# A change to a kernel

A Trainium2 kernel in raw Bass. Each change is traced through the code before it is run; then its result is given, and at the end why.

## The inputs

From the reference program:

~~~python
kernel_name = 'mk_vit_tower_d2_tok_img768_r4_1c9512'
~~~

The reference program's inputs, by name, type and shape:

~~~text
x: float32 [16, 3, 96, 96]
L0_tok_W_proj: float32 [192, 768]
L0_tok_b_proj: float32 [192]
L0_attn_gamma: float32 [192]
L0_attn_beta: float32 [192]
L0_attn_w_qkv: float32 [192, 2304]
L0_attn_w_out: float32 [768, 192]
L0_attn_b_out: float32 [192]
L0_ffn_w_in: float32 [1024, 192]
L0_ffn_g_in: float32 [192]
L0_ffn_w_out: float32 [192, 512]
L0_ffn_g_out: float32 [512]
L1_attn_qkv_weight: float32 [576, 192]
L1_attn_q_bias: float32 [192]
L1_attn_v_bias: float32 [192]
L1_attn_proj_weight: float32 [192, 192]
L1_attn_proj_bias: float32 [192]
L1_attn_ttt_lr_weight: float32 [12, 1, 192]
L1_attn_ttt_lr_bias: float32 [12, 1]
L1_attn_ttt_norm_weight: float32 [12, 16]
L1_attn_ttt_norm_bias: float32 [12, 16]
L1_attn_W1: float32 [12, 16, 16]
L1_attn_b1: float32 [12, 1, 16]
L1_ffn_gate_w: float32 [8, 192]
L1_ffn_w13: float32 [8, 1024, 192]
L1_ffn_w2: float32 [8, 192, 512]
L1_ffn_norm_w: float32 [8, 192]
~~~

## The kernel

This version passes the check below. Parts that the changes do not touch are left out, as marked.

~~~python
import math
from contextlib import ExitStack
import numpy as np
import concourse.bass as bass
from concourse import mybir
F32, F16, U32 = mybir.dt.float32, mybir.dt.float16, mybir.dt.uint32
ALU, ACT, AX = mybir.AluOpType, mybir.ActivationFunctionType, mybir.AxisListType
B, NP, D = 16, 36, 192
T = B * NP
CPP = 768
KC = CPP // 128
NT = -(-T // 128)
# ... lines 13 to 21 left out
E, CAP = 8, int(math.ceil(1.25 * 2 * T / 8))
SH = CAP // 2
LATE = (E - 3, E - 2, E - 1)
SLOTS = (E - len(LATE)) * CAP
# ... lines 26 to 39 left out
def tower(nc, d, out):
    ctx = ExitStack()
    with ctx:
# ... lines 43 to 52 left out
        arenaK = sb("arena_k", [128, K_W + WQKV_W])
# ... lines 54 to 124 left out
        ohT = carve(at, len(LATE), 2, T, rows=SH, dt=F16)
# ... lines 126 to 130 left out
        yp2 = [carve(at, 2, 2, D, rows=SH, dt=F16) for _ in LATE]
# ... lines 132 to 195 left out
        cws, cwx = sb("cws", [SH, len(LATE), 2]), sb("cwx", [SH, len(LATE), 2, 2])
# ... lines 197 to 217 left out
        negated = sem("expert_hi_negated")
# ... lines 219 to 237 left out
        ring = [0, list(range(8))]
        def plan(*key, at=None):
            if at is None:
                at = ring[1][ring[0] % len(ring[1])]
                ring[0] += 1
            use[key] = (at, count[at])
            count[at] += 1
# ... lines 245 to 258 left out
                plan("PV", s - 4)
            if 0 <= s - 3 < PAIRS:
                plan("PT", s - 3, 0)
                plan("PT", s - 3, 1)
            if s < 3:
                for hp in (2 * s, 2 * s + 1):
                    plan("k", hp, 1)
                    plan("q", hp, 1)
            if s + 1 < PAIRS:
                plan("S", s + 1)
            if s >= PAIRS + 1:
                plan("wo", s - PAIRS - 1)
        for i in range(3, NT):
            plan("wo", i)
        IDLE = ring[1][ring[0] % 8]
        idle_from = count[IDLE]
        ring = [0, [b for b in range(8) if b != IDLE]]
        FFN_ORDER = [("xiT", 0), ("xiT", 1), ("xiT", 2), ("gate", 0), ("gate", 1), ("xiT", 3), ("xiT", 4)] + [
            ("gate", i) for i in range(2, NT)]
        for key, i in FFN_ORDER:
            plan(key, i)
            if key == "gate":
                plan("up", i)
        plan("wz")
        for i in range(NT):
            plan("yiT", i)
            plan("down", i)
        for i in range(NT):
            plan("x1T", i)
        for n in range(2):
            for key in ("B", "A"):
                for t in range(3 * n, 3 * n + 3):
                    plan(key, t)
            if n == 0:
                for j in range(2):
                    for m in range(2):
                        plan("Q", j, m)
        for n in range(2):
            for t in range(3 * n, 3 * n + 4):
                if t < 3 * n + 3:
                    plan("gW", t, 0)
                    plan("gW", t, 1)
                if t >= 3 * n + 1:
                    plan("Z", t - 1)
            plan("var", n)
        for n in range(2):
            for j in range(2):
                plan("R", n, j)
        for i in range(NT):
            plan("proj", i)
        plan("logits")
        for i in range(NT):
            plan("x2T", i)
        plan("pos")
        plan("z", 0)
        plan("tok")
        for s in range(E + 1):
            if s == 1:
                ring = [0, list(range(8))]
            if s < E:
# ... lines 319 to 332 stand in the diff
            plan("acc", b, at=others[b])
        def at_bank(*key):
            return bank[use[key][0]]
        def claim(eng, *key):
            b, n = use[key]
            if n:
                eng.wait_ge(free[b], n)
            return bank[b]
        def wait_full(eng, *key):
            b, n = use[key]
            eng.wait_ge(full[b], n + 1)
            return bank[b]
        def wait_evac(eng, *key):
            b, n = use[key]
            eng.wait_ge(free[b], n + 1)
        def fills(ins, *key):
            ins.then_inc(full[use[key][0]], 1)
        def frees(ins, *key):
            ins.then_inc(free[use[key][0]], 1)
        class Steps:
            def __init__(self, eng, s):
                self.eng, self.s, self.n = eng, s, 0
            def do(self, ins):
                ins.then_inc(self.s, 1)
                self.n += 1
            def settle(self):
                if self.n:
                    self.eng.wait_ge(self.s, self.n)
            def then(self, ins):
                self.do(ins)
                self.settle()
        def expert_high(pool, e):
            if e == 0:
                wait_full(pool, "PV", PAIRS - 1)
            if e == E - 1:
                wait_full(pool, "proj", NT - 1)
            nc.gpsimd.dma_start(w13p[e][:, 0], d["w13"][:, e]).then_inc(expert_loaded[e], 16)
            nc.gpsimd.dma_start(w2p[e][:, 0], d["w2"][:, e]).then_inc(expert_loaded[e], 16)
        def negate_high(act, e):
            act.wait_ge(expert_loaded[e], 32)
            nc.scalar.activation(w13p[e][:, 1], w13p[e][:, 0], ACT.Copy, scale=-1.0).then_inc(negated, 1)
            nc.scalar.activation(w2p[e][:, 1], w2p[e][:, 0], ACT.Copy, scale=-1.0).then_inc(negated, 1)
        def expert_low(pool, e):
            pool.wait_ge(negated, 2 * e + 2)
            nc.gpsimd.dma_start(w13p[e][:, 1], d["w13"][:, e], accum_op=ALU.add).then_inc(expert_loaded[e], 16)
            nc.gpsimd.dma_start(w2p[e][:, 1], d["w2"][:, e], accum_op=ALU.add).then_inc(expert_loaded[e], 16)
        block = ctx.enter_context(nc.Block())
        @block.sync
        def _(sp):
            def load(dst, name, src=None):
                sp.dma_start(dst, d[name] if src is None else src).then_inc(loaded(name), 16)
            for k in range(KC):
                sp.dma_start(xraw[:, k, :], d["xT"][:, k, :]).then_inc(loaded(f"x{k}"), 16)
                sp.dma_start(wpraw[:, k, :], d["wpT"][:, k, :]).then_inc(loaded(f"x{k}"), 16)
            load(rows[:], "rows", d["rows"].partition_broadcast(128))
            load(idf[:], "idf")
            load(cols[:], "cols")
            load(idh[:], "idh")
            for name, o in (("wv", 2 * AH * AD), ("wk", AH * AD), ("wq", 0)):
                load(wqkvraw[:, :, o:o + AH * AD], name, d["wqkv"][:, :, o:o + AH * AD])
# ... lines 393 to 422 left out
            for e in range(E):
                if e not in LATE:
# ... lines 425 to 433 left out
        def _(pe):
# ... lines 435 to 540 left out
            def keep_awake(n):
                for _ in range(n):
                    mm(bank[IDLE][:, :], idh[:, :], tri[:, 0:1].broadcast_to([128, 512]), start=True, stop=True)
            pe.wait_ge(free[IDLE], idle_from)
            pe.wait_ge(loaded("tri"), 16)
            keep_awake(20)
# ... lines 547 to 563 left out
            for key, i in FFN_ORDER:
                (xi_transposed if key == "xiT" else gate_up)(i)
                if (key, i) == ("xiT", 2):
                    keep_awake(3)
# ... lines 568 to 575 left out
            for i in range(NT):
                r = rows_of(i)
                if i == 0:
                    keep_awake(10)
# ... lines 580 to 585 left out
                keep_awake(3)
                wait_evac(pe, "yiT", i)
                bk = claim(pe, "down", i)
                for m in range(4):
                    ins = mm(bk[0:r, 0:D], yiT[:, i % 2, m, 0:r], w2q[:, m, :], start=m == 0, stop=m == 3)
                fills(ins, "down", i)
                keep_awake(8 if i == 3 else 4)
            for i in range(NT):
                x_transposed("x1T", 1, (i,))
                keep_awake(2)
# ... lines 596 to 646 left out
            for n in range(2):
                keep_awake(18 if n == 0 else 20)
                for t in range(3 * n, 3 * n + 4):
                    if t < 3 * n + 3:
                        weight_gradient(t)
                        keep_awake(2)
# ... lines 653 to 660 left out
            for n in range(2):
                keep_awake(0 if n == 0 else 4)
# ... lines 663 to 670 left out
            keep_awake(4)
# ... lines 672 to 688 left out
            for i in range(NT):
                x_transposed("x2T", 2, (i,))
                keep_awake(2)
# ... lines 692 to 694 left out
            keep_awake(10)
# ... lines 696 to 704 left out
            keep_awake(8)
            def rows_transposed(e):
# ... lines 707 to 712 left out
                if e not in LATE:
# ... lines 714 to 734 left out
                            r = rows_of(i)
                            ins = mm(bk[0:SH, E * s:E * s + E], ohc[0:r, x, i, SH * s:SH * s + SH], tok16[0:r, x, i, :],
                                     start=x == 0 and i == 0, stop=x == 1 and i == NT - 1)
                fills(ins, "tok")
            def slot_weights(e):
                n = LATE.index(e)
                pe.wait_ge(oh_done, 2 + n)
                pe.wait_ge(cw_done, 1)
                bk = at_bank("z", e)
                for s in range(2):
                    for i in range(NT):
                        r = rows_of(i)
                        ins = mm(bk[0:SH, 2 * CAP + 2 * s:2 * CAP + 2 * s + 2], oh[0:r, (n + 1) % 2, i, SH * s:SH * s + SH],
                                 cwp[0:r, i, e, :], start=i == 0, stop=i == NT - 1)
                fills(ins, "z", e)
                for c in range(2):
                    bk = claim(pe, "posb", e, c)
                    for i in ((0, 1, 2), (3, 4))[c]:
                        r = rows_of(i)
                        o = 128 * (i - 3 * c)
                        ins = mm(bk[0:SH, o:o + r], pos16[0:r, i, e:e + 1].broadcast_to([r, SH]), idh[0:r, 0:r],
                                 start=True, stop=True)
                    fills(ins, "posb", e, c)
            def up_gate(e):
                wait_evac(pe, "z", e)
                pe.wait_ge(expert_loaded[e], 64)
                for rnd in range(2):
                    for key, o in (("g", 0), ("u", FH)):
                        bk = claim(pe, key, e, rnd)
                        for m in range(2):
                            f = o + 128 * (2 * rnd + m)
                            n = 0
                            for wx, zx in ((0, 0), (0, 1), (1, 0)):
                                for j in range(2):
                                    ins = mm(bk[:, CAP * m:CAP * m + CAP], w13p[e][:, wx, j, f:f + 128], zp2[e % 2][:, zx, j, :],
                                             start=n == 0, stop=n == 5)
                                    n += 1
                        fills(ins, key, e, rnd)
            def down(e):
                pe.wait_ge(act_lo, e + 1)
                bk = claim(pe, "y", e)
                for s in range(2):
                    n = 0
                    for m in range(4):
                        for wx, ax in ((0, 0), (0, 1), (1, 0)):
                            ins = mm(bk[0:SH, D * s:D * s + D], actp2[e % 2][:, ax, m, SH * s:SH * s + SH], w2p[e][:, wx, m, :],
                                     start=n == 0, stop=n == 11)
                            n += 1
                fills(ins, "y", e)
            def combine(e):
                pe.wait_ge(yp_done, LATE.index(e) + 1)
                pe.wait_ge(oht_done, LATE.index(e) + 1)
                for i in range(NT):
                    r = rows_of(i)
                    for s in range(2):
                        for x in range(2):
                            ins = mm(at_bank("acc", i // 2)[0:r, D * (i % 2):D * (i % 2) + D], ohT[:, LATE.index(e), s, 128 * i:128 * i + r],
                                     yp2[LATE.index(e)][:, x, s, :], start=False,
                                     stop=e == E - 1 and s == 1 and x == 1 and (i % 2 == 1 or i == NT - 1))
                    if e == E - 1 and (i % 2 == 1 or i == NT - 1):
# ... lines 795 to 811 stand in the diff
                r, n = (128, 2 * D) if b < 2 else (T - 512, D)
                mm(bk[0:r, 0:n], tri[:, 0:1].broadcast_to([128, r]), tri[:, 0:1].broadcast_to([128, n]), start=True, stop=False)
            for e in LATE:
                combine(e)
        @block.vector
        def _(dve):
            st_ = Steps(dve, dve_s)
            v = nc.vector
            def stats(i, A, c, second=None):
                r = rows_of(i)
                st_.then(v.bn_stats(st[0:r, i, :], h[0:r, i, :]))
                st_.then(v.bn_aggr(mv[0:r, i, :], st[0:r, i, :]))
                if second:
                    st_.do(v.tensor_scalar(arg[0:r, NT + i:NT + i + 1], mv[0:r, i, 1:2], *second, ALU.mult, ALU.add))
                v.tensor_scalar(arg[0:r, i:i + 1], mv[0:r, i, 1:2], A, c, ALU.mult, ALU.add).then_inc(ln_arg, 1)
            def normalise(n, i, last=True):
                r = rows_of(i)
                dve.wait_ge(ln_pow, n)
                ins = v.tensor_scalar(xc[0:r, i, :], h[0:r, i, :], mv[0:r, i, 0:1], rs[0:r, i:i + 1], ALU.subtract, ALU.mult)
                if last:
                    ins.then_inc(ln_x, 1)
                return ins
            for k in range(KC):
                dve.wait_ge(x_hi, 2 * k + 2)
                v.tensor_tensor(xpT[:, 1, k, :], xraw[:, k, :], xpT[:, 0, k, :], ALU.subtract).then_inc(x_lo, 1)
                v.tensor_tensor(wp16[:, 1, k, :], wpraw[:, k, :], wp16[:, 0, k, :], ALU.subtract).then_inc(x_lo, 1)
            dve.wait_ge(loaded("rows"), 16)
            for i in range(NT):
                r = rows_of(i)
                bk = wait_full(dve, "embed", i)
                frees(v.tensor_tensor(h[0:r, i, :], bk[0:r, 0:D], row("b_proj", r), ALU.add), "embed", i)
                wait_evac(dve, "embed", i)
                stats(i, 1.0 + 1e-5, 1e-10)
                if i >= 1:
                    normalise(i, i - 1)
            normalise(NT, NT - 1)
            dve.wait_ge(wv_hi, 1)
            v.tensor_tensor(wqkv[:, 1, :, 1536:], wqkvraw[:, :, 1536:], wqkv[:, 0, :, 1536:], ALU.subtract).then_inc(wv_lo, 1)
            for i in range(NT):
                r = rows_of(i)
                dve.wait_ge(xn_hi, i + 1)
                v.tensor_tensor(x16[:, 1, :, 128 * i:128 * i + r], xnT[:, :, 128 * i:128 * i + r],
                                x16[:, 0, :, 128 * i:128 * i + r], ALU.subtract).then_inc(xn_lo, 1)
            for n in range(2):
                dve.wait_ge(wqk_hi, n + 1)
                o = slice(768 - 768 * n, 1536 - 768 * n)
                v.tensor_tensor(wqkv[:, 1, :, o], wqkvraw[:, :, o], wqkv[:, 0, :, o], ALU.subtract).then_inc(wqk_lo, 1)
            dve.wait_ge(loaded("w_in"), 16)
            dve.wait_ge(loaded("w_out2"), 16)
            v.tensor_reduce(wsum[0:HF, 0:1], stage13[:, :, :], AX.XY, ALU.add, apply_absolute_value=True).then_inc(wq_part, 1)
            v.tensor_reduce(wsum[:, 1:2], stage2[:, :, :], AX.XY, ALU.add, apply_absolute_value=True).then_inc(wq_part, 1)
            for i in range(NT):
                r = rows_of(i)
                for c in range(2):
                    bk = wait_full(dve, "v", i, c)
                    dve.wait_ge(v_hi, 2 * i + c + 1)
                    frees(v.tensor_tensor(v_sb[0:r, i, 6 * c:6 * c + 6, :, 1], bk[0:r, 0:384].rearrange("p (h c) -> p h c", h=6),
                                          v_sb[0:r, i, 6 * c:6 * c + 6, :, 0], ALU.subtract), "v", i, c)
            bk = wait_full(dve, "wmean")
            st_.do(v.tensor_scalar(mw[:, 0:1], bk[:, 0:1], 1.0 / (2 * FH * D), 1e-5, ALU.mult, ALU.max))
# ... lines 872 to 999 left out
            for s in range(NT + 4):
# ... lines 1001 to 1031 left out
                if 0 <= s - 4:
                    i, r = s - 4, rows_of(s - 4)
                    bk = wait_full(dve, "down", i)
                    frees(v.scalar_tensor_tensor(out=h[0:r, i, :], in0=bk[0:r, 0:D], scalar=c2[0:r, i:i + 1], in1=h[0:r, i, :],
                                                 op0=ALU.mult, op1=ALU.add), "down", i)
                    wait_evac(dve, "down", i)
# ... lines 1038 to 1203 left out
            def onehots_t(e):
                wait_evac(dve, "posb", e, 0)
                wait_evac(dve, "posb", e, 1)
                n = LATE.index(e)
                st_.do(v.tensor_scalar(ohT[:, n, 0, :], posb[:, :], slot[:, 0:1], None, ALU.is_equal))
                v.tensor_scalar(ohT[:, n, 1, :], posb[:, :], slot[:, 1:2], None, ALU.is_equal).then_inc(oht_done, 1)
            def z_low(e):
                bk = wait_full(dve, "z", e)
                dve.wait_ge(z_hi, e + 1)
                if e in LATE:
                    n = LATE.index(e)
# ... lines 1215 to 1230 left out
            def activated_low(e):
                wait_evac(dve, "u", e, 0)
                wait_evac(dve, "u", e, 1)
                dve.wait_ge(act_hi, e + 1)
                v.tensor_tensor(actp2[e % 2][:, 1], actf[:, :, :], actp2[e % 2][:, 0], ALU.subtract).then_inc(act_lo, 1)
            def routing_weights():
                dve.wait_ge(ex1, 1)
                st_.then(v.tensor_scalar(wts[:, :, 2], wts[:, :, 1], 1.0, None, ALU.add))
                st_.then(v.reciprocal(wts[:, :, 2], wts[:, :, 2]))
                st_.then(v.tensor_tensor(wts[:, :, 3], wts[:, :, 1], wts[:, :, 2], ALU.mult))
                st_.do(v.tensor_tensor(wm1[:], m1[:], wts[:, :, 2:3].broadcast_to([128, NT, E]), ALU.mult))
                st_.do(v.tensor_tensor(wm2[:], m2[:], wts[:, :, 3:4].broadcast_to([128, NT, E]), ALU.mult))
                st_.settle()
                st_.then(v.tensor_tensor(cw[:], wm1[:], wm2[:], ALU.add))
                st_.do(v.tensor_copy(cwp[:, :, :, 0], cw[:]))
                st_.do(v.tensor_tensor(kp[:], kp[:], cw[:], ALU.mult))
                st_.do(v.tensor_copy(pos16[:], posf[:]))
                st_.settle()
                v.tensor_tensor(cwp[:, :, :, 1], cw[:], cwp[:, :, :, 0], ALU.subtract).then_inc(cw_done, 1)
                st_.then(v.tensor_reduce(kw[:], kp[:], AX.X, ALU.add))
            def choices():
                v.tensor_tensor(tok16[:], mm2[:], tid[:, :].unsqueeze(1).unsqueeze(3).broadcast_to([128, 2, NT, E]),
                                ALU.mult).then_inc(tok_done, 1)
                st_.then(v.tensor_tensor(mt2[:], mm2[:], posf[:].unsqueeze(1).broadcast_to([128, 2, NT, E]), ALU.mult))
                st_.then(v.tensor_reduce(dsum[:], mt2[:], AX.X, ALU.add))
                for x in range(2):
                    for i in range(NT):
                        r = rows_of(i)
                        ins = v.tensor_scalar(ohc[0:r, x, i, :], iota[0:r, :], dsum[0:r, x, i:i + 1], None, ALU.is_equal)
                        if x == 0 or i < NT - 1:
                            st_.do(ins)
                ins.then_inc(picked, 1)
            def token_index():
                bk = wait_full(dve, "tok")
                frees(v.tensor_scalar(tok_at[:], bk[0:SH, 0:2 * E].rearrange("p (s e) -> p s e", s=2), float(T), None, ALU.add), "tok")
            def get_index():
                st_.do(v.tensor_scalar(fits[:], posf[:], float(CAP), None, ALU.is_lt))
                st_.then(v.tensor_tensor(row_at[:], posf[:], rowbase[:, :].unsqueeze(1).broadcast_to([128, NT, E]), ALU.add))
                st_.then(v.tensor_tensor(row_at[:], row_at[:], fits[:], ALU.mult))
                st_.then(v.tensor_tensor(row_at[:], row_at[:], early[:, :].unsqueeze(1).broadcast_to([128, NT, E]), ALU.mult))
                st_.then(v.tensor_tensor(mt2[:], mm2[:], row_at[:].unsqueeze(1).broadcast_to([128, 2, NT, E]), ALU.mult))
                st_.then(v.tensor_reduce(dsum[:], mt2[:], AX.X, ALU.add))
                v.tensor_scalar(get_at[:], dsum[:], spare[:, 0:1], None, ALU.add).then_inc(get_done, 1)
            def y_weighed(e):
                n = LATE.index(e)
                bk = wait_full(dve, "y", e)
                if n:
                    dve.wait_ge(yp_done, n)
                for k in range(2):
                    ins = v.tensor_scalar(yf[:, k, :], bk[0:SH, D * k:D * k + D], cws[:, n, k:k + 1], None, ALU.mult)
                    if k == 0:
                        st_.do(ins)
                frees(ins, "y", e)
                wait_evac(dve, "y", e)
                st_.then(v.tensor_copy(yp2[n][:, 0], yf[:, :, :]))
                v.tensor_tensor(yp2[n][:, 1], yf[:, :, :], yp2[n][:, 0], ALU.subtract).then_inc(yp_done, 1)
            def add_rows(x):
                for i in range(NT):
                    r = rows_of(i)
                    st_.do(v.scalar_tensor_tensor(out=h[0:r, i, :], in0=gat[0:r, x, i, :], scalar=wts[0:r, i, 2 + x:3 + x],
                                                  in1=h[0:r, i, :], op0=ALU.mult, op1=ALU.add))
                st_.settle()
            onehots(0, 0)
            x_low(range(2, NT))
            choices()
            z_low(0)
            token_index()
# ... lines 1298 to 1310 stand in the diff
                    for i in range(NT):
                        r = rows_of(i)
                        st_.do(v.scalar_tensor_tensor(out=h[0:r, i, :], in0=xc[0:r, i, :], scalar=kw[0:r, i:i + 1],
                                                      in1=h[0:r, i, :], op0=ALU.mult, op1=ALU.add))
                    st_.settle()
                if s == 2:
                    onehots(LATE[0], 1)
                if s == 3:
                    wait_full(dve, "z", 0)
                    onehots(LATE[1], 0)
                if s == 5:
                    wait_full(dve, "z", LATE[0])
                    onehots(LATE[2], 1)
                if s + 1 in LATE:
                    onehots_t(s + 1)
                if s - 1 in LATE[0:2]:
                    y_weighed(s - 1)
            y_weighed(LATE[2])
            for x in range(2):
                dve.wait_ge(gathered[x], 16 * NT)
                add_rows(x)
            st_.settle()
            for i in range(NT):
                r = rows_of(i)
                bk = wait_full(dve, "acc", i // 2)
                v.tensor_tensor(h[0:r, i, :], bk[0:r, D * (i % 2):D * (i % 2) + D], h[0:r, i, :], ALU.add).then_inc(fin, 1)
        @block.scalar
        def _(act):
            st_ = Steps(act, act_s)
            a = nc.scalar.activation
            def table(function):
                act.wait_ge(pool_s, 1)
                st_.then(a(warm[:, :], half_[:, 0:1], function, scale=-1.0))
            for k in range(KC):
                act.wait_ge(loaded(f"x{k}"), 32)
                a(xpT[:, 0, k, :], xraw[:, k, :], ACT.Copy).then_inc(x_hi, 1)
                a(wp16[:, 0, k, :], wpraw[:, k, :], ACT.Copy).then_inc(x_hi, 1)
            act.wait_ge(loaded("cols"), 16)
            act.wait_ge(loaded("wv"), 16)
            a(wqkv[:, 0, :, 1536:], wqkvraw[:, :, 1536:], ACT.Copy).then_inc(wv_hi, 1)
            act.wait_ge(loaded("wk"), 16)
            a(wqkv[:, 0, :, 768:1536], wqkvraw[:, :, 768:1536], ACT.Copy).then_inc(wqk_hi, 1)
            for i in range(NT):
                r = rows_of(i)
                bk = wait_full(act, "xnT", i)
                for j in range(2):
                    ins = a(xnT[:, j, 128 * i:128 * i + r], bk[0:HF, 128 * j:128 * j + r], ACT.Identity,
                            scale=cols[:, j:j + 1], bias=cols[:, 2 + j:3 + j])
                frees(ins, "xnT", i)
                wait_evac(act, "xnT", i)
                a(x16[:, 0, :, 128 * i:128 * i + r], xnT[:, :, 128 * i:128 * i + r], ACT.Copy).then_inc(xn_hi, 1)
            act.wait_ge(loaded("wq"), 16)
            a(wqkv[:, 0, :, 0:768], wqkvraw[:, :, 0:768], ACT.Copy).then_inc(wqk_hi, 1)
            for i in range(NT):
                r = rows_of(i)
                for c in range(2):
                    bk = wait_full(act, "v", i, c)
                    a(v_sb[0:r, i, 6 * c:6 * c + 6, :, 0], bk[0:r, 0:384].rearrange("p (h c) -> p h c", h=6),
                      ACT.Copy).then_inc(v_hi, 1)
# ... lines 1370 to 1419 left out
            negate_high(act, 0)
# ... lines 1421 to 1434 left out
            for s in range(NT + 3):
# ... lines 1436 to 1447 left out
                if 0 <= s - 3:
                    i, r = s - 3, rows_of(s - 3)
                    bk = wait_full(act, "yiT", i)
                    if i >= 2:
                        wait_full(act, "down", i - 2)
# ... lines 1453 to 1455 left out
                    i, r = s - 2, rows_of(s - 2)
                    act.wait_ge(y_round, i + 1)
                    if i >= 2:
                        wait_full(act, "yiT", i - 2)
                    a(yi[0:r, i % 2, :], sg[0:r, i % 4, :], ACT.Identity, bias=nmagic[0:r, 0:1]).then_inc(yi_done, 1)
                if s == 6:
                    wait_evac(act, "wz")
                    act.wait_ge(loaded("lrT"), 16)
                    a(wb16[:, 0], wb[:, :, :], ACT.Copy).then_inc(tw_hi, 1)
            for i in range(NT):
                r = rows_of(i)
                bk = wait_full(act, "x1T", i)
                a(xnp[:, 0, :, 128 * i:128 * i + r], bk[0:HF, 0:256].rearrange("p (j n) -> p j n", j=2)[:, :, 0:r],
                  ACT.Copy).then_inc(x1_hi, 1)
            def k_masked(t):
                bk = wait_full(act, "A", t)
                for b in range(G3):
                    ins = a(Km[:, G3 * t + b, :, 0:HF], bk[0:TR, 0:D].rearrange("p (j n) -> p j n", j=2), ACT.Copy,
                            scale=bmask[:, b:b + 1])
                frees(ins, "A", t)
            def z_square(n):
                wait_evac(act, "B", 3 * n + 2)
                a(SQ[:, 3 * n:3 * n + 3, :], CZ[:, 3 * n:3 * n + 3, D:2 * D], ACT.Square).then_inc(tt_sq, 1)
            def rates(n):
                a(sig[:, 3 * n:3 * n + 3, :], CZ[:, 3 * n:3 * n + 3, 2 * D:], ACT.Sigmoid).then_inc(tt_sig, 1)
            def z_out(u):
                bk = wait_full(act, "Z", u)
                z = bk[0:HF, 0:2 * TR].rearrange("p (j n) -> p j n", j=2)
                if u >= 3:
                    wait_full(act, "var", 0)
                a(sqf[:, u % 3], z, ACT.Square).then_inc(z_squared, 1)
                frees(a(zT[:, u], z, ACT.Copy), "Z", u)
            def roots(k):
                n = k % 2
                if k < 2:
                    act.wait_ge(tt_var, k + 1)
                else:
                    wait_evac(act, "var", n)
                a(hv[1][:, n * 36:n * 36 + 36], hv[0][:, n * 36:n * 36 + 36], ACT.Sqrt).then_inc(tt_sqrt, 1)
            table(ACT.Sqrt)
            act.wait_ge(loaded("tables"), 16 * len(TABLES))
            z_square(0)
            k_masked(0)
            roots(0)
            rates(0)
            for t in range(1, 3):
                k_masked(t)
            table(ACT.Sqrt)
            for j in range(2):
                for n in range(2):
                    bk = wait_full(act, "Q", j, n)
                    ins = a(q32[0:HF, j, 288 * n:288 * n + 288], bk[0:HF, 0:288], ACT.Identity, bias=cols[:, 8 + j:9 + j])
                    frees(ins, "Q", j, n)
            for t in range(3, 6):
                k_masked(t)
            z_square(1)
            roots(1)
            rates(1)
            table(ACT.Sqrt)
# ... lines 1515 to 1528 stand in the diff
                if i == 0:
                    wait_full(act, "proj", NT - 1)
                frees(a(xnT[:, :, 128 * i:128 * i + r], bk[0:HF, 0:256].rearrange("p (j n) -> p j n", j=2)[:, :, 0:r],
                        ACT.Copy), "x2T", i)
            for i in range(NT):
                r = rows_of(i)
                act.wait_ge(xs_f, i + 1)
                a(xsp[0:r, 0, i, :], xs[0:r, i, :], ACT.Copy).then_inc(xs_hi, 1)
            act.wait_ge(lam, 1)
            a(wts[:, :, 1], wts[:, :, 0], ACT.Exp).then_inc(ex1, 1)
            table(ACT.Silu)
            def z_high(e):
                bk = wait_full(act, "z", e)
                if e >= 2:
                    wait_full(act, "u", e - 2, 1)
                if e in LATE:
                    st_.do(a(cwx[:, LATE.index(e)], bk[0:SH, 2 * CAP:2 * CAP + 4].rearrange("p (s x) -> p s x", s=2), ACT.Copy))
                st_.do(a(zp2[e % 2][:, 0, 0, :], bk[0:HF, 0:CAP], ACT.Copy, scale=nw[:, 0, e:e + 1]))
                a(zp2[e % 2][:, 0, 1, :], bk[0:HF, CAP:2 * CAP], ACT.Copy, scale=nw[:, 1, e:e + 1]).then_inc(z_hi, 1)
            def positions(e):
                if e > LATE[0]:
                    act.wait_ge(oht_done, LATE.index(e))
                for c in range(2):
                    bk = wait_full(act, "posb", e, c)
                    n = (384, T - 384)[c]
                    frees(a(posb[:, 384 * c:384 * c + n], bk[0:SH, 0:n], ACT.Copy), "posb", e, c)
            def gates(e):
                for rnd in range(2):
                    bk = wait_full(act, "g", e, rnd)
                    if e >= 1:
                        wait_evac(act, "u", e - 1, rnd)
                    frees(a(sgm[:, rnd, :], bk[:, 0:2 * CAP], ACT.Silu), "g", e, rnd)
            def activated_high(e):
                wait_evac(act, "u", e, 0)
                wait_evac(act, "u", e, 1)
                if e >= 2:
                    wait_full(act, "y", e - 2)
                a(actp2[e % 2][:, 0], actf[:, :, :], ACT.Copy).then_inc(act_hi, 1)
            def y_copied(e):
                bk = wait_full(act, "y", e)
                if e >= 2:
                    act.wait_ge(y_stored[e - 2], 16)
                frees(a(ys[:, e % 2], bk[0:SH, 0:2 * D], ACT.Copy), "y", e)
# ... lines 1572 to 1589 stand in the diff
            st_ = Steps(pool, pool_s)
            g = nc.gpsimd
            g.memset(half_[:], -0.5).then_inc(pool_s, 1)
            g.memset(zero[:], 0.0).then_inc(placed, 1)
            st_.n += 1
            st_.do(g.memset(ones16[:], 1.0))
            st_.do(g.memset(ones[:], 1.0))
            st_.do(g.memset(nmagic[:], -MAGIC))
            st_.do(g.memset(am[:], 0.0))
            st_.do(g.memset(qT[:, :, :, T:], 0.0))
            st_.settle()
            g.memset(arenaK[:, 0:K_W], 0.0).then_inc(zeroed, 1)
            def power(sem_in, n, i, o, sem_out):
                r = rows_of(i)
                pool.wait_ge(sem_in, n)
                g.tensor_tensor(rs[0:r, o + i:o + i + 1], arg[0:r, o + i:o + i + 1], half_[0:r, 0:1], ALU.pow).then_inc(sem_out, 1)
            def weight_low(n, w, w16):
                pool.wait_ge(tw_hi, n + 1)
                g.tensor_tensor(w16[:, 1], w[:, :, :], w16[:, 0], ALU.subtract).then_inc(tw_lo, 1)
            for i in range(NT):
                power(ln_arg, i + 1, i, 0, ln_pow)
            pool.wait_ge(wqk_lo, 2)
            pool.wait_ge(wv_lo, 1)
            wait_full(pool, "embed", NT - 1)
            g.memset(arenaV[0:72, :], 0.0).then_inc(zeroed, 1)
            pool.wait_ge(ln_x, NT)
            pool.wait_ge(loaded("rows"), 16)
            for i in range(NT):
                r = rows_of(i)
                ins = g.tensor_tensor(h[0:r, i, :], h[0:r, i, :], row("b_out", r), ALU.add)
                if i < NT - 1:
                    st_.do(ins)
            ins.then_inc(hbias, 1)
            for p in range(PAIRS):
                pool.wait_ge(rinved, p + 1)
                pv = P[:, p % 3, :].rearrange("p (h k) -> p h k", k=NP)
                g.tensor_tensor(pv, pv, ri[:, p % 2, :].unsqueeze(2).broadcast_to([128, AH, NP]), ALU.mult).then_inc(normed, 1)
            expert_high(pool, 0)
            for i in range(NT):
                power(ln_arg, NT + i + 1, i, 0, ln_pow)
            weight_low(0, wa, wa16)
            for e in range(1, E - 1):
                expert_high(pool, e)
            for s in range(NT + 1):
                if s < NT:
                    i, r = s, rows_of(s)
                    wait_evac(pool, "up", i)
                    g.tensor_tensor(sg[0:r, i % 4, :], y[0:r, i % 3, :], row("g_out", r), ALU.mult).then_inc(yg_done, 1)
                if s >= 1:
                    power(arg2, s, s - 1, NT, pow2)
            expert_low(pool, 0)
            for i in range(NT):
                power(ln_arg, 2 * NT + i + 1, i, 0, ln_pow)
            g.memset(xnp[:, :, :, T:], 0.0).then_inc(zeroed, 1)
            pool.wait_ge(ln_x, 2 * NT)
            for i in range(NT):
                r = rows_of(i)
                ins = g.tensor_tensor(h[0:r, i, :], h[0:r, i, :], row("pb", r), ALU.add)
                if i < NT - 1:
                    st_.do(ins)
            ins.then_inc(hbias, 1)
            wait_full(pool, "down", NT - 1)
            pool.wait_ge(loaded("tables"), 16 * len(TABLES))
            for t in range(TT):
                st_.do(g.tensor_copy(Km[:, G3 * t:G3 * t + G3, :, HF], bmask[:, :].unsqueeze(2).broadcast_to([TR, G3, 2])))
            st_.do(g.memset(q32[0:HF, :, T:], 0.0))
# ... lines 1656 to 1661 stand in the diff
                both = [x[0:r, :].rearrange("p (x n) -> p x n", x=2)[:, :, i] for x in (rs, arg, half_)]
                g.tensor_tensor(both[0], both[1], both[2], ALU.pow).then_inc(ln_pow, 1)
                if i == 1:
                    wait_full(pool, "proj", NT - 1)
                    st_.then(g.memset(lg[:], 0.0))
                    g.memset(posf[:], 0.0).then_inc(zeroed, 1)
            pool.wait_ge(cleared, 32)
            pool.wait_ge(x_stored, 16 * NT)
            wait_evac(pool, "tok")
            for e in range(1, E):
# ... lines 1672 to 1684 stand in the diff
                    pool.wait_ge(y_stored[e], 16)
            for x in range(2):
                for i in range(NT):
                    r = rows_of(i)
                    nc.gpsimd.indirect_dma_start(gat[0:r, x, i, :], None, y_scr[:, :],
                                                 bass.IndirectOffsetOnAxis(ap=get_at[0:r, x, i:i + 1], axis=0)).then_inc(gathered[x], 16)
def laid_out(x):
    c = np.ascontiguousarray
    def tiles(a, p):
        return c(a.reshape(a.shape[0] // p, p, *a.shape[1:]).swapaxes(0, 1))
    patches = x["x"].reshape(B, 3, 6, 16, 6, 16).transpose(1, 3, 5, 0, 2, 4).reshape(CPP, T)
    rows = [x["L1_attn_v_bias"], x["L0_tok_b_proj"], x["L1_attn_ttt_lr_bias"].reshape(-1), x["L0_attn_b_out"], x["L0_ffn_g_in"],
            x["L0_ffn_g_out"], x["L1_attn_proj_bias"], x["L1_attn_ttt_norm_weight"].reshape(-1),
            x["L1_attn_ttt_norm_bias"].reshape(-1), x["L1_attn_b1"].reshape(-1)]
    qkv = x["L1_attn_qkv_weight"]
    img = np.arange(TR) // NP
    head = np.arange(HF) // TD
    return {
        "xT": tiles(patches, 128),
        "wpT": tiles(x["L0_tok_W_proj"].T, 128),
        "rows": np.concatenate(rows),
        "cols": c(np.concatenate([x[n].reshape(2, HF) for n in (
            "L0_attn_gamma", "L0_attn_beta", "L1_attn_ttt_norm_weight", "L1_attn_ttt_norm_bias", "L1_attn_q_bias")]).T),
        "wqkv": tiles(x["L0_attn_w_qkv"], HF),
        "woT": tiles(x["L0_attn_w_out"], 128),
        "w_in": tiles(x["L0_ffn_w_in"].T, HF),
        "w_out2": tiles(x["L0_ffn_w_out"].T, 128),
        "wa": tiles(qkv[0:2 * D].T, HF),
        "wvT": tiles(qkv[2 * D:].T, HF),
        "wkn": tiles(qkv[D:2 * D], HF),
        "lrT": tiles(x["L1_attn_ttt_lr_weight"].reshape(TH, D).T, HF),
        "w1s": tiles(x["L1_attn_W1"].reshape(D, TD), HF),
        "wpj": tiles(x["L1_attn_proj_weight"].T, HF),
        "gateT": tiles(x["L1_ffn_gate_w"].T, HF),
        "nw": tiles(x["L1_ffn_norm_w"].T, HF),
        "w13": c(x["L1_ffn_w13"].transpose(2, 0, 1).reshape(2, HF, E, 2 * FH).transpose(1, 2, 0, 3)),
        "w2": c(x["L1_ffn_w2"].transpose(2, 0, 1).reshape(4, 128, E, D).transpose(1, 2, 0, 3)),
        "idf": np.eye(128, dtype=np.float32),
        "idh": np.eye(128, dtype=np.float16),
        "tri": np.triu(np.ones((128, 128)), 1).astype(np.float16),
        "iota": c(np.broadcast_to(np.arange(CAP), (128, CAP)).astype(np.float16)),
        "rowbase": (CAP * np.arange(E)[None, :] - SLOTS - np.arange(128)[:, None]).astype(np.float32),
        "spare": (SLOTS + np.arange(128)[:, None]).astype(np.float32),
        "tid": (128 * np.arange(NT)[None, :] + np.arange(128)[:, None] - T).astype(np.float32),
        "early": c(np.broadcast_to(~np.isin(np.arange(E), LATE), (128, E)).astype(np.float32)),
        "iota8": c(np.broadcast_to(np.arange(E), (128, E)).astype(np.float32)),
        "slot": np.arange(CAP).reshape(2, SH).T.astype(np.float32).copy(),
        "bmask": (img[:, None] == np.arange(G3)).astype(np.float32),
        "hsel": c((np.arange(D)[:, None] // TD == np.arange(TH)).astype(np.float32).reshape(2, HF, TH).swapaxes(0, 1)),
        "bd": np.concatenate([head[:, None] == head[None, :], np.ones((1, HF), bool)]).astype(np.float32),
    }
def kernel(**inputs):
    import concourse.bacc as _bacc
    from concourse.bass_utils import run_bass_kernel_spmd as _run
    nc = _bacc.Bacc("TRN2", target_bir_lowering=False, num_devices=1)
    arrays = laid_out({k: np.asarray(v) for k, v in inputs.items()})
    d = {}
    for name, a in arrays.items():
        d[name] = nc.dram_tensor(f"in_{name}", a.shape, mybir.dt.from_np(a.dtype), kind="ExternalInput").ap()
# ... lines 1744 to 1747 left out
~~~

## The check

Each version is built for the chip and then run in the instruction-level simulator with its race detector on. The run must end, and the outputs must be finite and agree with the reference within bounds. A version can fail by a data race, a semaphore race, a deadlock, NaN or inf, wrong values, a read of memory that it has not written, or a refusal by the build. The simulator fills memory that was never written with NaN and refuses most reads of bytes that still belong to an earlier tile.

## Change 1, to the kernel above

~~~diff
--- before.py
+++ after.py
@@ -319,14 +319,12 @@
                 for r in range(2):
                     plan("g", s, r)
                     plan("u", s, r)
-            if s == 0:
-                plan("y", 0)
             if s + 1 < E:
                 plan("z", s + 1)
                 if s + 1 in LATE:
                     plan("posb", s + 1, 0)
                     plan("posb", s + 1, 1)
-            if s >= 2:
+            if s >= 1:
                 plan("y", s - 1)
         others = [b for b in range(8) if b != use[("y", E - 1)][0]]
         for b in range(3):
@@ -795,17 +793,19 @@
                         fills(ins, "acc", i // 2)
             rows_selected(0)
             tokens_of_slots()
-            keep_awake(5)
+            keep_awake(4)
             for s in range(E + 1):
                 if s < E:
                     up_gate(s)
                 if s == 0:
-                    down(0)
+                    keep_awake(4)
                 if s + 1 < E:
                     rows_transposed(s + 1)
                     if s + 1 in LATE:
                         slot_weights(s + 1)
-                if s >= 2:
+                if s == 0:
+                    keep_awake(6)
+                if s >= 1:
                     down(s - 1)
             for b in range(3):
                 bk = claim(pe, "acc", b)
@@ -1298,13 +1298,12 @@
             for s in range(E + 1):
                 if s < E:
                     activated(s)
-                if s == 0:
-                    activated_low(0)
-                    routing_weights()
                 if s + 1 < E:
                     z_low(s + 1)
-                if 1 <= s < E:
+                if s < E:
                     activated_low(s)
+                if s == 0:
+                    routing_weights()
                 if s == 1:
                     get_index()
                 if s == 2:
@@ -1515,14 +1514,15 @@
             for u in range(3):
                 z_out(u)
             negate_high(act, 1)
+            negate_high(act, 2)
             roots(2)
+            negate_high(act, 3)
             for u in range(3, TT):
                 z_out(u)
             roots(3)
             table(ACT.Exp)
-            negate_high(act, 2)
-            negate_high(act, 3)
             negate_high(act, 4)
+            negate_high(act, 5)
             for i in range(NT):
                 r = rows_of(i)
                 bk = wait_full(act, "x2T", i)
@@ -1572,18 +1572,14 @@
             z_high(0)
             for s in range(E):
                 gates(s)
-                if s == 0:
-                    activated_high(0)
-                    y_copied(0)
                 if s + 1 < E:
                     z_high(s + 1)
                     if s + 1 in LATE:
                         positions(s + 1)
-                if s >= 1:
-                    activated_high(s)
-                if s >= 2 and s - 1 not in LATE:
+                activated_high(s)
+                if s >= 1 and s - 1 not in LATE:
                     y_copied(s - 1)
-                if s < 3:
+                if s in (1, 2):
                     negate_high(act, 5 + s)
         @block.gpsimd
         def _(pool):
@@ -1656,6 +1652,8 @@
             st_.settle()
             g.memset(q32[HF:HF + 1, :, :], 1.0).then_inc(zeroed, 1)
             expert_low(pool, 1)
+            expert_low(pool, 2)
+            expert_low(pool, 3)
             for i in range(NT):
                 r = rows_of(i)
                 pool.wait_ge(ln_arg, 3 * NT + i + 1)
@@ -1672,13 +1670,10 @@
                 for k in range(2):
                     nc.gpsimd.indirect_dma_start(zr[:, e - 1, D * k:D * k + D], None, x_scr[:, :],
                                                  bass.IndirectOffsetOnAxis(ap=tok_at[:, k, e:e + 1], axis=0)).then_inc(zr_loaded[e], 16)
-                if e == 1:
-                    expert_low(pool, 2)
-                    expert_low(pool, 3)
                 if e == 2:
                     expert_high(pool, E - 1)
-                if 3 <= e < E - 1:
-                    expert_low(pool, e + 1)
+                if 2 <= e < E - 2:
+                    expert_low(pool, e + 2)
             pool.wait_ge(get_done, 1)
             for e in range(E):
                 if e not in LATE:
~~~

### Trace

1. Hunks in order.
- Plan: `y` 0 moves from s=0 to s=1; every `y` is now planned as `s - 1` for s >= 1. This alters banks and `free`/`full` counts.
- PE: `down(0)` moves to s=1, with `keep_awake` 4, 4 and 6 on bank `IDLE`.
- DVE: at s=0 `z_low(1)` precedes `activated_low(0)` and `routing_weights()`.
- ACT before the loop: experts 2 and 3 are negated around `roots(2)`, and 4 and 5 after `table(ACT.Exp)`.
- ACT loop: `z_high(1)` precedes `activated_high(0)`, `y_copied(0)` moves to s=1, and experts 6 and 7 are negated at s=1, 2.
- Pool: `expert_low` 2 and 3 move ahead of the powers, and 4..7 move to e=2..5.

2. Does the plan order still equal the PE order? Plan s=0 is g,u,g,u,z1. PE s=0 runs `up_gate(0)`, which claims g,u per round, then `rows_transposed(1)`. Plan s=1 is g,u,g,u,z2,y0; PE does `up_gate(1)`, `rows_transposed(2)`, `down(0)`. Plan s=4 adds `posb` 5,0 and 5,1 before y3, and `slot_weights(5)` claims them before `down(3)`. At s=8 only y7 remains. The orders agree.

3. Banks. In the seven-bank ring the tail is pos, z0, tok, g, u, g, u, z1, so z1 now takes the bank of `pos`. The evacuation of `pos` is in left-out lines. However, `choices()` reads `posf` and `token_index()` follows it, before the gather that feeds z1, and `claim` waits for the free count in any case. From s=1 the ring restarts:
- s=1: 0..3, z2 in 4, y0 in 5.
- s=2: 6,7,0,1, z3 in 2, y1 in 3.
- s=3: 4..7, z4 in 0, y2 in 1.
- s=4, 5, 6: 2..5, z in 6, posb in 7 and 0, y in 1.
- s=7: 2..5, y6 in 6.
- s=8: y7 in 7.
`others` is then 0..6, so acc gets 0, 1, 2, clear of y7.

4. Can a claim wait on a release behind it?
- y0 in bank 5 is next claimed by u(3,0) on PE s=3; its release is `y_copied(0)` on ACT s=1.
- y1 in bank 3 is claimed by u(4,0); it is released on ACT s=2.
- y2 in bank 1 is claimed by y3 on PE s=4; it is released on ACT s=3.
- y3 goes to y4 at s=5, released on ACT s=4. y4 goes to y5 at s=6, released on ACT s=5.
- y5 goes to acc 1, released by `y_weighed(5)` on DVE s=6.
- y6 in bank 6 needs z7 evacuated, which `wait_evac(pe, "z", e)` in `up_gate(7)` already requires.
- y7 in bank 7 needs posb(7,0), released by `positions(7)`.
No claim points backwards.

5. Does the idle filler hit a live bank? `IDLE` re-enters only at `if s == 1: ring = [0, list(range(8))]`. `keep_awake(4)` and `keep_awake(6)` both lie in PE s=0, ahead of `up_gate(1)`. Earlier readers were awaited by `pe.wait_ge(free[IDLE], idle_from)`. The filler increments nothing, so the next occupant's count is unchanged. The Trainium skill's PSUM page says matmul writes land in issue order and a `first_mm` matmul clears the bits and overwrites, so the next owner's `start=True` is sound.

6. First pass across engines. PE finishes g,u of expert 0. ACT runs `gates(0)`, then `z_high(1)` needs z1 full: PE needs only the gather of expert 1, without `down(0)`. The gather waits for `cleared`, `x_stored` and the evacuation of tok; `token_index()` precedes the DVE loop. The sync engine's stores are left out; nothing printed links them to `cw_done`. DVE runs `activated(0)`, then `z_low(1)` on `z_hi` >= 2, supplied by `z_high(1)`. ACT then runs `activated_high(0)`, giving `act_hi` = 1; DVE gives `act_lo` = 1. At s=1 `down(0)` passes `act_lo >= 1` and ACT reaches `y_copied(0)` after `activated_high(1)`, whose u(1) precedes `down(0)` on PE. No cycle.

7. Buffer reuse. `actf` is single: `activated(1)` follows `activated_low(0)` on DVE, and that waited `act_hi >= 1`, so ACT's read is over. `actp2[e % 2]` for e=2: `activated_high(2)` waits full y0, incremented by `down(0)` on PE s=1. For e=7 it waits y5, from PE s=6. `zp2[0]` for z2 waits full u(0,1). `sgm` waits for evacuation of u(e-1). `ys[:, 0]` for e=2 waits `y_stored[0]`. All guards remain.

8. Routing values. `kw` is first used at s=2, after `routing_weights()` at s=0. `cwp` and `pos16` are read by `slot_weights(5)` behind `cw_done >= 1`, on PE s=4. `get_index()` at s=1 reads `mm2` and `posf` and rewrites `mt2`/`dsum`; `choices()` was earlier on DVE. `Steps` counts cumulatively, so after the regrouping each `settle()` still covers the `Steps` calls before it.

9. `negated` count. ACT negates 0,1,2,3,4,5 and then `5 + s` for s=1, 2, giving 6 and 7: each once, ascending. So `negated >= 2 * e + 2` still means that both halves of e are complete. `expert_loaded[e]` reaches 32 from the two high loads only, since the low loads wait for the negation. `up_gate` waits 64. The accumulates therefore follow the completed copies, as the Trainium skill's DMA page requires of a DMA dependent on earlier data.

10. Can the moved Pool waits deadlock? `expert_low(3)` needs 8, so `negate_high(3)`, behind `roots(2)`, which waits for evacuation of var 0. That result comes from Z tiles 0..2, before proj. The Pool steps now held back begin with `pool.wait_ge(ln_arg, 3 * NT + i + 1)`, the post-proj normalisation. The `q32` memsets and their `zeroed` increment precede the low loads. The DVE's var code is left out, but no later Pool product seems usable there. `expert_high` 1..6 were issued long before.

11. Pool loop: e=2 issues `expert_high(7)` and then `expert_low(4)` (needs 10), e=3 `expert_low(5)` (needs 12); both come from ACT before its loop. e=4 gathers 4, then needs 14: negation 6 on ACT s=1 depends on z2, gathered at e=2. e=5 needs 16: negation 7 on ACT s=2 depends on z3, gathered at e=3, and on high load 7 from e=2. Experts 4..7 get exactly one low load each; 0..3 have theirs. Closed.

12. Do earlier writes to `w13p[e][:, 1]` and `w2p[e][:, 1]` overlay live data? The allocations are left out. The high halves of 1..6 were already written before the FFN loop, and only 0 and 7 carry reuse waits in `expert_high`. Expert 7 is negated at the same place as before. This suggests free tiles for 2..5 but does not prove it.

13. Operands are unchanged: Copy activations, subtracting DVE ops, SWDGE accumulating casts. The riskiest new access is the early negation and accumulate of experts 2, 3 and 5; its ordering closes by `pool.wait_ge(negated, 2 * e + 2)`, with the hidden address overlay as the residual doubt. The bank rotation closes by `claim`. A pass is expected.

Verdict before the run: it passes the check (chance of passing: 84 in 100).

### Result

The version passed the check. It also gave the right result on a Trainium2 chip.

## Why change 1 passed

A near version failed with a data race:

~~~text
RaceCondition: Single-core race (core 0)
READ(arena_k) without proper synchronization with prior op WRITE(arena_k) that updates expert7_loaded to 48, but this READ only waited on expert7_loaded >= 32. Both are SDMA packets (numbered per (queue, engine) ring, over the whole run, in the order their producers registered them): prior is packets on SWDGE queue 0 (qPoolDynamic) engines 0,1,2,3,4,5,6,7,8,9,10,11,12,13,14,15 (#40 on engine 0); current is packets on SWDGE queue 0 (qPoolDynamic) engines 0,1,2,3,4,5,6,7,8,9,10,11,12,13,14,15 (#44 on engine 0): same ring (engine 0), but no packet from #40 up to (not including) #44 carries DMB, a [cut]
[cut]
~~~

From that version to this one:

~~~diff
--- before.py
+++ after.py
@@ -1675,6 +1675,4 @@
                 if 2 <= e < E - 2:
                     expert_low(pool, e + 2)
-                if e == E - 2:
-                    expert_low(pool, E - 1)
             pool.wait_ge(get_done, 1)
             for e in range(E):
~~~

The delicate place is the moved low-half schedule. Each `expert_low(pool, e)` accumulates into `w13p[e][:, 1]` and `w2p[e][:, 1]`, and its only wait is `pool.wait_ge(negated, 2 * e + 2)`. That orders it after the negation, hence after `expert_loaded[e]` at 32, but not after another low load. It is sound only if each expert is issued once.

With E = 8, `if 2 <= e < E - 2:` runs for e = 2..5 and issues `expert_low(pool, e + 2)` for 4..7, so expert 7 is served at e = 5.

The near version kept `if e == E - 2:` with `expert_low(pool, E - 1)`, which served it again at e = 6. The second call's wait for 16 was already met. Its accumulate reads arena_k, which the first had written while raising expert7_loaded to 48, and only 32 was guaranteed, as the message says. The message names arena_k and the counts; that the pair is the two `w13` accumulates is likely.

The Trainium skill's DMA page states the rule: wait for the earlier DMA's semaphore before another accumulate on the same bytes. A second ordered accumulate would still add the weights twice (not run). Elsewhere the order closes through `claim`, `act_lo` and `expert_loaded[e]` at 64.

The trace in hindsight. The forecast was right. Step 11 decided it: it ran the Pool loop with real values and found "Experts 4..7 get exactly one low load each", the property the near version broke; step 9 gave the matching counts of 32 and 64. The recount of the banks in step 3, the claims in step 4 and the thresholds 10, 12, 14 and 16 agrees with the code. Steps 3, 6, 10 and 12 rested partly on left-out lines, and "accumulating casts" in step 13 assumed a tile type that is not printed. The pass and the correct chip result settle step 12's overlay doubt for this version, and the doubt in step 10 about the left-out variance code.

To carry over. When accumulating DMAs are moved to other trips of a loop, list the index each trip issues, including special cases after the range. Confirm that each target is accumulated once, or that a wait covers the earlier accumulate.
